# A change to a kernel

A Trainium2 kernel in Tile. Each change is traced through the code before it is run; then its result is given, and at the end why.

## The inputs

The reference program's inputs, by name, type and shape:

~~~text
x: float32 [6250, 256]
src: int32 [100000]
dst: int32 [100000]
edge_attr_64: float32 [100000, 64]
L0_gnn_We: float32 [64, 256]
L0_gnn_be: float32 [256]
L0_gnn_W1: float32 [256, 256]
L0_gnn_b1: float32 [256]
L0_gnn_W2: float32 [256, 256]
L0_gnn_b2: float32 [256]
L0_gnn_gamma: float32 [256]
L0_gnn_beta: float32 [256]
L0_mix_ln1_w: float32 [256]
L0_mix_ln1_b: float32 [256]
L0_mix_Wx: float32 [256, 256]
L0_mix_bx: float32 [256]
L0_mix_Wq: float32 [32, 32]
L0_mix_Wk: float32 [32, 32]
L0_mix_Wv: float32 [32, 32]
L0_mix_Wo: float32 [256, 256]
L0_mix_bo: float32 [256]
L0_mix_ln2_w: float32 [256]
L0_mix_ln2_b: float32 [256]
L0_mix_W1: float32 [1024, 256]
L0_mix_b1: float32 [1024]
L0_mix_W2: float32 [256, 1024]
L0_mix_b2: float32 [256]
L0_ffn_W_gat: float32 [256, 16]
L0_ffn_att_src: float32 [4, 4]
L0_ffn_att_dst: float32 [4, 4]
L0_ffn_b_gat: float32 [16]
L0_ffn_ln_gamma: float32 [16]
L0_ffn_ln_beta: float32 [16]
L0_ffn_W1: float32 [4, 256, 512]
L0_ffn_b1: float32 [4, 512]
L0_ffn_W2: float32 [4, 512, 256]
L0_ffn_b2: float32 [4, 256]
L0_ffn_edge_index: int32 [2, 131072]
~~~

## The kernel

This version passes the check below. Parts that the changes do not touch are left out, as marked.

~~~python
from contextlib import ExitStack
import concourse.bass as bass
import concourse.tile as tile
from concourse import mybir
from concourse.masks import make_identity
from concourse._compat import with_exitstack
F32 = mybir.dt.float32
BF = mybir.dt.bfloat16
I32 = mybir.dt.int32
AF = mybir.ActivationFunctionType
OP = mybir.AluOpType
AX = mybir.AxisListType
PSUM = bass.MemoryType.PSUM
DRAM = bass.MemoryType.DRAM
P = 128
D = 256
KD = D // P
EDIM = 64
MH = 1024
MC = MH // P
NX = 4
XH = 512
XC = XH // P
NH = 4
NC16 = NH * NX
ROW = NC16 + NH
KHI = 64
KEYS = KHI * P
EPS = 1e-5
BIG = 1e30
GW = 4
EG = 8
HALF = EG // 2
AHEAD = 2
HG = 8
KEYBIT = 1 << 29
CW = 64
SURE = 12 * CW * P
@with_exitstack
def gps_layer_kernel(ctx: ExitStack, tc: tile.TileContext, a: dict, out: bass.AP):
    nc = tc.nc
    N = a["x"].shape[0]
    NQ = a["eaQ"].shape[0]
    NE = a["gat_dst"].shape[0]
    NT = (N + P - 1) // P
    NG = (NT + GW - 1) // GW
    NU = NQ * EG
    NUE = a["srcT"].shape[1]
    assert NUE % 2 == 0 and NU - EG < NUE <= NU
    CG = NE // P
    assert NE % P == 0 and NT <= KHI and N <= KEYS
    def rows(t):
        return min(P, N - t * P)
    def group(g):
        t0 = g * GW
        nt = min(GW, NT - t0)
        return t0, nt, min(GW * P, N - t0 * P)
    def parts(t0, nt):
        full = sum(rows(t0 + i) == P for i in range(nt))
        got = [(P, 0, full)] if full else []
        if full < nt:
            got.append((rows(t0 + full), full, 1))
        return got
    const = ctx.enter_context(tc.tile_pool(name="const", bufs=1))
    dram = ctx.enter_context(tc.tile_pool(name="scratch", bufs=1, space=DRAM))
    psum = ExitStack()
    general = [psum.enter_context(tc.tile_pool(name="psum", bufs=5, space=PSUM))]
    pmsg = psum.enter_context(tc.tile_pool(name="pmsg", bufs=1, space=PSUM))
    pwin = psum.enter_context(tc.tile_pool(name="pwin", bufs=1, space=PSUM))
    def bank(name):
        return general[0].tile([P, 512], F32, tag="bank", name=name)
    ident = const.tile([P, P], F32, name="ident")
    make_identity(nc, ident)
    jmp = const.tile([P, P], F32, name="jmp")
    nc.gpsimd.iota(jmp, pattern=[[1, P]], base=0, channel_multiplier=-1, allow_small_or_imprecise_dtypes=True)
    below = const.tile([P, P], F32, name="below")
    nc.vector.tensor_scalar(below, jmp, 0.0, None, op0=OP.is_lt)
    above = const.tile([P, P], F32, name="above")
    nc.vector.tensor_scalar(above, jmp, 0.0, None, op0=OP.is_gt)
    iotaf = const.tile([P, P], F32, name="iotaf")
    nc.gpsimd.iota(iotaf, pattern=[[1, P]], base=0, channel_multiplier=0, allow_small_or_imprecise_dtypes=True)
    iotah = const.tile([P, P], F32, name="iotah")
# ... lines 83 to 86 left out
    pcol = const.tile([P, 1], F32, name="pcol")
    nc.gpsimd.iota(pcol, pattern=[[1, 1]], base=0, channel_multiplier=1, allow_small_or_imprecise_dtypes=True)
    ones = const.tile([P, P], F32, name="ones")
    nc.vector.memset(ones, 1.0)
    eps = const.tile([P, 1], F32, name="eps")
    nc.vector.memset(eps, EPS)
    blocks = const.tile([P, P], F32, name="blocks")
# ... lines 94 to 96 left out
    def load(name, shape, pool=const, eng=None):
        t = pool.tile(shape, a[name].dtype, name="w_" + name)
        src = a[name]
        if len(shape) == 3 and len(src.shape) == 2:
            src = src.rearrange("(k p) n -> p k n", p=P)
        (eng or nc.sync).dma_start(t, src)
        return t
    def load_row(name, n, r=P):
        t = const.tile([r, n], F32, name="r_" + name)
        src = a[name]
        nc.sync.dma_start(t, bass.AP(tensor=src.tensor, offset=src.offset, ap=[[0, r], [1, n]]))
        return t
    def load(name, shape, pool=const, eng=None):
        t = pool.tile(shape, a[name].dtype, name="w_" + name)
        src = a[name]
        if len(shape) == 3 and len(src.shape) == 2:
            src = src.rearrange("(k p) n -> p k n", p=P)
        (eng or nc.scalar).dma_start(t, src)
        return t
    def load_row(name, n, pool=const, col0=0):
        t = pool.tile([P, n], F32, name="r_" + name)
        src = a[name]
        nc.scalar.dma_start(t, bass.AP(tensor=src.tensor, offset=src.offset, ap=[[0, P], [1, n]]))
        return t
    tab_all = const.tile([P, NT, ROW], F32, name="tab_all")
    adst_all = const.tile([P, NT, 8], F32, name="adst_all")
    gate = const.tile([P, NT, NX], F32, name="gate")
    has = const.tile([P, KHI], F32, name="has")
    start_i = const.tile([P, KHI], I32, name="start_i")
    end_i = const.tile([P, KHI], I32, name="end_i")
    live = const.tile([P, 1], I32, name="live")
    hif = const.tile([P, CG], BF, name="hif")
    lof = const.tile([P, CG], BF, name="lof")
    xn_d = dram.tile([N, D], F32, name="xn_d")
    xb_d = dram.tile([N, D], F32, name="xb_d")
    xmT_d = dram.tile([NG, P, KD, GW * P], F32, name="xmT_d")
    x1_d = dram.tile([N, D], F32, name="x1_d")
    xlT_d = dram.tile([NG, P, KD, GW * P], F32, name="xlT_d")
    tab_d = dram.tile([N, ROW], F32, name="tab_d")
    late_d = dram.tile([N + P, D], F32, name="late_d")
    st_d = dram.tile([NE + P, 8], F32, name="st_d")
    srt_d = dram.tile([NE], I32, name="srt_d")
    sum_d = dram.tile([NE, ROW + NH], F32, name="sum_d")
    y_d = dram.tile([NG, P, NX, GW, D], F32, name="y_d")
    def layernorm(pool, src, dst, t0, nt):
        st = pool.tile([P, GW, 6], F32, tag="ln_st", name="ln_st")
        mv = pool.tile([P, GW, 2], F32, tag="ln_mv", name="ln_mv")
        rs = pool.tile([P, GW], F32, tag="ln_rs", name="ln_rs")
# ... lines 145 to 153 left out
    def transpose_group(src, t0, nt, evict):
        for k in range(KD):
            ps = bank("tr")
            for i in range(nt):
                r = rows(t0 + i)
                nc.tensor.transpose(ps[:, i * P:i * P + r], src[:r, i, k * P:(k + 1) * P], ident[:r, :r])
            evict(k, ps)
    def node_rows(ap, t0, r, f, n):
        b = (t0 + f) * P
        return ap[b:b + (n - 1) * P + r, :].rearrange("(t p) d -> p t d", p=r)
    def load_nodes(pool, tag, ap, t0, nt, bufs=None):
        t = pool.tile([P, GW, D], F32, tag=tag, name=tag, bufs=bufs)
        for r, f, n in parts(t0, nt):
            nc.sync.dma_start(t[:r, f:f + n, :], node_rows(ap, t0, r, f, n))
        return t
    res = ctx.enter_context(ExitStack())
    eb = res.enter_context(tc.tile_pool(name="edge_b", bufs=1))
    with tc.tile_pool(name="pa", bufs=4) as pa:
        be = load_row("be", D, eb)
        for g in range(NG):
            t0, nt, cols = group(g)
            xt = load_nodes(pa, "xt", a["x"], t0, nt)
            xn = pa.tile([P, GW, D], F32, tag="xn", name="xn")
# ... lines 177 to 182 left out
    WIN = P // 2
    srcI = eb.tile([P, NUE], I32, name="srcI")
    nc.scalar.dma_start(srcI, a["srcT"])
    we = eb.tile([P, D], F32, name="we")
    for h in range(2):
        nc.scalar.dma_start(we[h * EDIM:(h + 1) * EDIM, :], a["We"])
    rel = eb.tile([P, NU], F32, name="rel")
    early = ExitStack()
    ep = early.enter_context(tc.tile_pool(name="edge_p", bufs=1))
    dstI = ep.tile([P, NUE], I32, name="dstI")
    nc.scalar.dma_start(dstI, a["dstT"])
    base = ep.tile([P, NU], F32, name="base")
    nc.gpsimd.iota(base, pattern=[[WIN, NQ], [0, EG]], base=-WIN, channel_multiplier=0,
                   allow_small_or_imprecise_dtypes=True)
    dstF = ep.tile([P, NU], F32, name="dstF")
# ... lines 198 to 200 left out
    late = ep.tile([P, NU], F32, name="late")
# ... lines 202 to 206 left out
    anyp = ep.tile([P, 1], F32, name="anyp")
    nc.vector.tensor_reduce(anyp, late, AX.X, OP.add)
    with tc.tile_pool(name="zero", bufs=1) as zp:
        ZW = 2048
        zf = zp.tile([P, ZW], F32, name="zf")
# ... lines 212 to 217 left out
    def tile_ok(u):
        return HALF <= u < NUE
    def edge_half(ea, i):
        s, h, j = i // 4, i // 2 % 2, i % 2
        c = (2 * s + j) * P
        return ea[h * EDIM:(h + 1) * EDIM, c:c + P], we[h * EDIM:(h + 1) * EDIM, :]
    def gather_src(xg, u):
        nc.gpsimd.indirect_dma_start(
            out=xg, out_offset=None, in_=xb_d[:, :],
            in_offset=bass.IndirectOffsetOnAxis(ap=srcI[:, u:u + 1], axis=0))
    pa_ = bank("any")
    nc.tensor.matmul(pa_[0:1, 0:1], anyp, ones[:, 0:1], start=True, stop=True)
    anyi = ep.tile([1, 1], I32, name="anyi")
    nc.vector.tensor_copy(anyi, pa_[0:1, 0:1])
    n_late = nc.values_load(anyi[0:1, 0:1], min_val=0, max_val=NU * P)
    with tc.If(n_late > 0):
        with tc.tile_pool(name="late", bufs=2) as lp:
            todump = lp.tile([P, NU], F32, name="todump", bufs=1)
            nc.vector.tensor_scalar(todump, dstF, -1.0, float(N), op0=OP.mult, op1=OP.add)
            nc.vector.tensor_scalar(todump, todump, pcol, None, op0=OP.add)
            for q in range(NQ):
                ea = lp.tile([P, HALF * P], F32, tag="ea", name="ea")
                nc.sync.dma_start(ea, a["eaQ"][q])
                for i in range(EG):
# ... lines 242 to 244 left out
                    xg = lp.tile([P, D], F32, tag="xg", name="xg")
# ... lines 246 to 249 left out
                    m = lp.tile([P, D], F32, tag="m", name="m")
# ... lines 251 to 254 left out
                    S = lp.tile([P, P], F32, tag="S", name="S")
                    nc.vector.tensor_scalar(S, pt[:, :P], dstF[:, u:u + 1], None, op0=OP.is_equal)
                    B = lp.tile([P, P], F32, tag="B", name="B")
                    nc.vector.tensor_tensor(B, S, below, OP.mult)
                    cnt = lp.tile([P, 1], F32, tag="cnt", name="cnt")
# ... lines 260 to 263 left out
                    idx = lp.tile([P, 1], I32, tag="idx", name="idx")
# ... lines 265 to 267 left out
                    ag = lp.tile([P, D], F32, tag="ag", name="ag")
# ... lines 269 to 275 left out
    resid = res.enter_context(tc.tile_pool(name="resid", bufs=1))
# ... lines 277 to 280 left out
    bdq = resid.tile([P, P], F32, name="bdq")
    bdkv = resid.tile([P, 2, P], F32, name="bdkv")
# ... lines 283 to 311 left out
    wmid = resid.tile([P, KD, D], F32, name="wmid")
    kmx = resid.tile([P, KD, NG], F32, name="kmx")
    kmax = resid.tile([P, KD], F32, name="kmax")
    kmr = resid.tile([P, KD, P], F32, name="kmr")
    kva = resid.tile([P, KD, P + 1], F32, name="kva")
    rk = res.enter_context(tc.tile_pool(name="rank_b", bufs=1))
    assert CG == 1024 and NE == P * CG and N <= KEYS == 1 << 13
    keys = [rk.tile([P, CG], F32, name=f"key{i}") for i in range(2)]
    with tc.tile_pool(name="split", bufs=1) as sp:
        si = sp.tile([P, CG], I32, name="si")
        nc.scalar.dma_start(si, a["gat_src"].rearrange("(p c) -> p c", p=P))
        nc.vector.tensor_scalar(si, si, float(N - 1), None, op0=OP.min)
        di = sp.tile([P, CG], I32, name="di")
        nc.scalar.dma_start(di, a["gat_dst"].rearrange("(p c) -> p c", p=P))
        nc.vector.tensor_scalar(di, di, float(KEYS - 1), None, op0=OP.min)
        ti = sp.tile([P, CG], I32, name="ti")
# ... lines 328 to 333 left out
    pi = rk.tile([P, 1], I32, name="pi")
    nc.vector.tensor_copy(pi, pcol)
    bits = rk.tile([P, 7], F32, name="bits")
    for j in range(7):
        bi = rk.tile([P, 1], I32, name=f"bi{j}")
        nc.vector.tensor_scalar(bi, pi, j, 1, op0=OP.logical_shift_right, op1=OP.bitwise_and)
        nc.vector.tensor_copy(bits[:, j:j + 1], bi)
    sg = rk.tile([P, 7], F32, name="sg")
    nc.vector.tensor_scalar(sg, bits, -2.0, 1.0, op0=OP.mult, op1=OP.add)
    nsg = rk.tile([P, 1], F32, name="nsg")
    nc.vector.tensor_scalar(nsg, sg[:, 0:1], -1.0, None, op0=OP.mult)
    turn = rk.tile([P, 7], F32, name="turn")
# ... lines 346 to 348 left out
        def stage(x, y, d):
            xv = x.rearrange("p (b t d) -> p b t d", t=2, d=d)
            yv = y.rearrange("p (b t d) -> p b t d", t=2, d=d)
            nc.vector.tensor_tensor(yv[:, :, 0, :], xv[:, :, 0, :], xv[:, :, 1, :], OP.min)
            nc.vector.tensor_tensor(yv[:, :, 1, :], xv[:, :, 0, :], xv[:, :, 1, :], OP.max)
        def swap(x, y):
            for h in range(2):
                ps = bank("srt")
                for b in range(4):
                    c = (4 * h + b) * P
                    nc.tensor.transpose(ps[:, b * P:(b + 1) * P], x[:, c:c + P], ident)
                nc.scalar.activation(y[:, h * 512:(h + 1) * 512], ps[:, :512], AF.Copy)
# ... lines 361 to 395 left out
    pd = res.enter_context(tc.tile_pool(name="pd", bufs=2))
    zs, hms = {}, {}
    def first_mix(g):
        t0, nt, cols = group(g)
        xn = load_nodes(pd, "xn", xn_d, t0, nt)
        y = pd.tile([P, GW, D], F32, tag="y", name="y")
        layernorm(pd, xn, y, t0, nt)
        yT = pd.tile([P, KD, GW * P], F32, tag="chT", name="yT", bufs=4)
# ... lines 404 to 406 left out
        xm = pd.tile([P, KD, GW * P], F32, tag="xm", name="xm", bufs=2)
# ... lines 408 to 418 left out
    def load_xm(g, cols):
        xm = pd.tile([P, KD, GW * P], F32, tag="xm", name="xm", bufs=2)
        nc.sync.dma_start(xm[:, :, :cols], xmT_d[g, :, :, :cols])
        return xm
    def k_rows():
        nc.vector.tensor_reduce(kmax, kmx, AX.X, OP.max)
        pr = bank("kmr")
        for o in range(KD):
            nc.tensor.matmul(pr[:, o * P:(o + 1) * P], kmax[:, o:o + 1].to_broadcast([P, P]), ident,
                             start=True, stop=True)
        nc.vector.tensor_copy(kmr, pr[:, :KD * P].rearrange("p (k c) -> p k c", k=KD))
        yield 2
    def second_mix(g):
        t0, nt, cols = group(g)
        xm = load_xm(g, cols)
        ek = pd.tile([P, GW, D], F32, tag="y", name="ek").rearrange("p t (k c) -> p t k c", k=KD)
        va = pd.tile([P, GW, KD, P + 1], F32, tag="va", name="va", bufs=1)
# ... lines 436 to 459 left out
    def mid_weights():
        for o in range(KD):
            rd = pd.tile([P, 1], F32, tag="rd", name="rd")
            nc.vector.reciprocal(rd, kva[:, o, P:P + 1])
            kn = pd.tile([P, P], F32, tag="kn", name="kn")
# ... lines 465 to 467 left out
            knT = pd.tile([P, P], F32, tag="knT", name="knT")
# ... lines 469 to 473 left out
    def third_mix(g):
        t0, nt, cols = group(g)
        xm = load_xm(g, cols)
        xn = load_nodes(pd, "xn", xn_d, t0, nt)
        hm = pd.tile([P, GW, D], F32, tag="hm", name="hm")
        hms[g] = hm, xn
        for i in range(nt):
# ... lines 481 to 485 left out
            mx = pd.tile([P, 8], F32, tag="qmx", name="qmx")
            nc.vector.tensor_reduce(mx[:r], pv[:r], AX.X, OP.max)
            q = pd.tile([P, 8, 32], F32, tag="q", name="q", bufs=3)
            nc.vector.tensor_tensor(q[:r], pv[:r], mx[:r].unsqueeze(2).to_broadcast([r, 8, 32]), OP.subtract)
            nc.scalar.activation(q[:r], q[:r], AF.Exp)
            sm = pd.tile([P, 8], F32, tag="qsm", name="qsm")
# ... lines 492 to 498 left out
            qT = pd.tile([P, KD, P], F32, tag="qT", name="qT", bufs=3)
# ... lines 500 to 506 left out
        y = pd.tile([P, GW, D], F32, tag="y", name="y")
        layernorm(pd, hm, y, t0, nt)
        yT = pd.tile([P, KD, GW * P], F32, tag="chT", name="yT", bufs=4)
# ... lines 510 to 512 left out
        hT = pd.tile([P, MC, GW * P], F32, tag="hT", name="hT", bufs=1)
# ... lines 514 to 527 left out
    def graph_mlp(g):
        t0, nt, cols = group(g)
# ... lines 530 to 533 left out
        zT = pd.tile([P, KD, GW * P], F32, tag="chT", name="zT", bufs=4)
        transpose_group(z, t0, nt, lambda k, ps: nc.scalar.activation(zT[:, k, :cols], ps[:, :cols], AF.Copy))
        yield 2 * nt
        h1 = pd.tile([P, KD, GW * P], F32, tag="chT", name="h1", bufs=4)
# ... lines 538 to 562 left out
        y = pd.tile([P, GW, D], F32, tag="y", name="y")
        layernorm(pd, v, y, t0, nt)
        lT = pd.tile([P, KD, GW * P], F32, tag="chT", name="lT", bufs=4)
# ... lines 566 to 576 left out
        for r, f, n in pts:
            s = (slice(0, r), slice(t0 + f, t0 + f + n))
            pr_ = pd.tile([P, GW, NC16], F32, tag="pr", name="pr_")
# ... lines 580 to 603 left out
    WORK = (6 + 2 + 6 + 8 + 2 + 32 + 2 + 4 + 4 + 2 + 1) * NT
    ew = res.enter_context(tc.tile_pool(name="edge_w", bufs=3))
    def sums(g):
        t0, nt, cols = group(g)
        z = load_nodes(ew, "z", xn_d, t0, nt)
        zl = load_nodes(ew, "zl", late_d, t0, nt, bufs=1)
        for r, f, n in parts(t0, nt):
            s = (slice(0, r), slice(f, f + n))
            nc.vector.tensor_add(z[s], z[s], zl[s])
        zs[g] = z
    def add_sums(pw, k, p0, p1):
        if not 0 <= k < NT:
            return
        p1 = min(p1, rows(k))
        if p0 < p1:
            z = zs[k // GW]
            nc.vector.tensor_add(z[p0:p1, k % GW, :], z[p0:p1, k % GW, :], pw[p0:p1, :D])
    def block(q):
        ea = ew.tile([P, HALF * P], F32, tag="ea", name="ea")
        nc.sync.dma_start(ea, a["eaQ"][q])
        S = ew.tile([P, EG, P], F32, tag="S", name="S", bufs=2)
        slots = iotaf if q % 2 else iotah
        nc.vector.tensor_tensor(S, slots.unsqueeze(1).to_broadcast([P, EG, P]),
                                rel[:, q * EG:(q + 1) * EG].unsqueeze(2).to_broadcast([P, EG, P]), OP.is_equal)
        return ea, S
    def gather_four(u):
        xg = ew.tile([P, HALF, D], F32, tag="xg", name="xg", bufs=AHEAD + 1)
        for j in range(HALF):
            if tile_ok(u + j):
                gather_src(xg[:, j, :], u + j)
        return xg
    def block_messages(q, ea, xgs):
        ms = {}
        for s in range(2):
# ... lines 638 to 641 left out
            ps = pmsg.tile([P, HALF, D], F32, tag="msg", name="msg")
# ... lines 643 to 645 left out
            m = ew.tile([P, HALF, D], F32, tag="m", name="m", bufs=3)
# ... lines 647 to 650 left out
    def block_sums(q, S, ms):
        pw = pwin.tile([P, 512], F32, tag="win", name="win")
        todo = [i for i in range(EG) if tile_ok(q * EG + i)]
        for i in todo:
            nc.tensor.matmul(pw[:, :D], S[:, i, :], ms[i // 4][:, i % 4, :],
                             start=i == todo[0], stop=i == todo[-1])
        if q % 2:
            add_sums(pw, q // 2, 0, P)
        else:
            add_sums(pw, q // 2 - 1, P // 2, P)
            add_sums(pw, q // 2, 0, P // 2)
# ... lines 662 to 666 left out
    done, blocked, before = 0, None, None
    for u in heads[:AHEAD]:
        xgs[u] = gather_four(u)
    gathered = min(AHEAD, len(heads))
# ... lines 671 to 685 left out
        before = (q, S, ms) if q < NQ else None
# ... lines 687 to 696 left out
    for _ in sorting:
        pass
    srcS = rk.tile([P, CG], I32, name="srcS")
    nc.vector.tensor_scalar(srcS, keys[0].bitcast(I32), KEYS - 1, None, op0=OP.bitwise_and)
    nc.sync.dma_start(srt_d.rearrange("(p c) -> p c", p=P), srcS)
    firstd = rk.tile([P, 1], I32, name="firstd")
    nc.vector.tensor_scalar(firstd, keys[0].bitcast(I32)[:, 0:1], 13, KEYS - 1,
                            op0=OP.logical_shift_right, op1=OP.bitwise_and)
    nc.vector.tensor_scalar(live, firstd, float(N), None, op0=OP.is_lt)
    res.close()
    psum.close()
    general[0] = ctx.enter_context(tc.tile_pool(name="psum2", bufs=8, space=PSUM))
    ROWM = ROW + NH
    chunks = [(o, CW) for o in range(0, SURE, CW * P)] + [(o, CW // 2) for o in range(SURE, NE, CW // 2 * P)]
    sec = ctx.enter_context(ExitStack())
    pe = sec.enter_context(tc.tile_pool(name="pe", bufs=1))
    pc = sec.enter_context(tc.tile_pool(name="pc", bufs=3))
    srcs = pe.tile([P, CG], I32, name="srcs")
# ... lines 715 to 718 left out
    car = [pe.tile([ROW, 1], F32, name=f"car{i}") for i in range(3)]
    for c, v in zip(car, (0.0, -BIG, 0.0)):
        nc.vector.memset(c, v)
    def gather_rows(o, w):
        G = pc.tile([P, w, ROWM], F32, tag=f"G{w}", name="G", bufs=6 if w == CW else 3)
        for c in range(w):
            nc.gpsimd.indirect_dma_start(
                out=G[:, c, :ROW], out_offset=None, in_=tab_d[:, :],
                in_offset=bass.IndirectOffsetOnAxis(ap=srcs[:, place[o] + c:place[o] + c + 1], axis=0))
        return G
    def carried(T, DD, k, op0, op1, before):
        ps = bank("cT")
        nc.tensor.transpose(ps[:k, :P], T[:, :k], ident)
        nc.tensor.transpose(ps[:k, P:2 * P], DD[:, :k], ident)
        td = pc.tile([ROW, 2 * P], F32, tag="td", name="td")
        nc.vector.tensor_copy(td[:k, :], ps[:k, :2 * P])
        run = pc.tile([ROW, P + 1], F32, tag="run", name="run")
        nc.vector.tensor_copy(run[:k, 0:1], before[:k, :])
        nc.vector.tensor_tensor_scan(run[:k, 1:], td[:k, P:], td[:k, :P], before[:k, :], op0=op0, op1=op1)
        nc.vector.tensor_copy(before[:k, :], run[:k, P:P + 1])
        pb = bank("cB")
        nc.tensor.transpose(pb[:, :k], run[:k, :P], ident[:k, :k])
        cr = pc.tile([P, ROW], F32, tag="cr", name="cr")
        nc.vector.tensor_copy(cr[:, :k], pb[:, :k])
        return cr
    def attend(o, w, G):
        A = pc.tile([P, w, 8], F32, tag=f"A{w}", name="A")
        nc.sync.dma_start(A, st_d[o:o + w * P, :].rearrange("(p w) k -> p w k", p=P))
        def tl(name, *shape):
            return pc.tile([P] + list(shape), F32, tag=f"{name}{w}", name=name, bufs=2)
        keep = tl("keep", w)
        nc.vector.tensor_scalar(keep, A[:, :, NH], -1.0, 1.0, op0=OP.mult, op1=OP.add)
        nb = tl("nb", w)
        nc.vector.tensor_scalar(nb, A[:, :, NH], -BIG, None, op0=OP.mult)
        nf = tl("nf", 1)
        nc.vector.tensor_reduce(nf, keep, AX.X, OP.min)
        nfb = tl("nfb", 1)
        nc.vector.tensor_scalar(nfb, nf, BIG, -BIG, op0=OP.mult, op1=OP.add)
        T = tl("T", ROW)
        DD = tl("DD", ROW)
        S = tl("S", ROW, w)
        for h in range(NH):
            nc.vector.tensor_tensor_scan(S[:, h, :], keep, A[:, :, h], 0.0, op0=OP.mult, op1=OP.add)
        nc.vector.tensor_copy(T[:, :NH], S[:, :NH, w - 1])
        nc.vector.tensor_copy(DD[:, :NH], nf.to_broadcast([P, NH]))
        ca = carried(T, DD, NH, OP.mult, OP.add, car[0])
        for h in range(NH):
            nc.vector.tensor_tensor_scan(S[:, h, :], keep, A[:, :, h], ca[:, h:h + 1], op0=OP.mult, op1=OP.add)
        ee = tl("ee", NH, w)
        nc.vector.tensor_add(ee, G[:, :, NC16:ROW].rearrange("p c h -> p h c"), S[:, :NH, :])
        nc.vector.scalar_tensor_tensor(ee, ee, 0.2, ee, op0=OP.mult, op1=OP.max)
        for h in range(NH):
            nc.vector.tensor_tensor_scan(S[:, h, :], nb, ee[:, h, :], -BIG, op0=OP.add, op1=OP.max)
        T2 = tl("T2", NH)
        nc.vector.tensor_copy(T2, S[:, :NH, w - 1])
        D2 = tl("D2", NH)
        nc.vector.tensor_copy(D2, nfb.to_broadcast([P, NH]))
        cm = carried(T2, D2, NH, OP.add, OP.max, car[1])
        M = tl("M", NH, w + 1)
        nc.vector.tensor_copy(M[:, :, 0], cm[:, :NH])
        for h in range(NH):
            nc.vector.tensor_tensor_scan(M[:, h, 1:], nb, ee[:, h, :], cm[:, h:h + 1], op0=OP.add, op1=OP.max)
        nc.vector.tensor_copy(G[:, :, ROW:].rearrange("p c h -> p h c"), M[:, :, 1:])
        dk = tl("dk", NH, w)
        nc.vector.tensor_sub(dk, M[:, :, :w], M[:, :, 1:])
        dl = tl("dl", NH)
        nc.vector.tensor_sub(dl, M[:, :, 0], M[:, :, w])
        nc.vector.tensor_scalar(dk, dk, 0.0, None, op0=OP.min)
        nc.vector.tensor_scalar(dl, dl, 0.0, None, op0=OP.min)
        nc.scalar.activation(dk, dk, AF.Exp)
        nc.scalar.activation(dl, dl, AF.Exp)
        nc.vector.tensor_tensor(dk, dk, keep.unsqueeze(1).to_broadcast([P, NH, w]), OP.mult)
        nc.vector.tensor_scalar(dl, dl, nf, None, op0=OP.mult)
        nc.vector.tensor_sub(ee, ee, M[:, :, 1:])
        nc.scalar.activation(ee, ee, AF.Exp)
# ... lines 794 to 797 left out
        head = [c // NX for c in range(NC16)] + list(range(NH))
        for c in range(ROW):
            nc.vector.tensor_tensor_scan(S[:, c, :], dk[:, head[c], :], G[:, :, c], 0.0, op0=OP.mult, op1=OP.add)
        nc.vector.tensor_copy(T, S[:, :, w - 1])
        nc.vector.tensor_copy(DD[:, :NC16].rearrange("p (h e) -> p h e", h=NH),
                              dl.unsqueeze(2).to_broadcast([P, NH, NX]))
        nc.vector.tensor_copy(DD[:, NC16:ROW], dl)
        cs = carried(T, DD, ROW, OP.mult, OP.add, car[2])
        for c in range(ROW):
            nc.vector.tensor_tensor_scan(G[:, :, c], dk[:, head[c], :], G[:, :, c], cs[:, c:c + 1],
                                         op0=OP.mult, op1=OP.add)
        nc.sync.dma_start(sum_d[o:o + w * P, :].rearrange("(p w) k -> p w k", p=P), G)
    def places():
        hist = bank("hist")
        iotar = ph.tile([P, P, HG], BF, name="iotar")
        nc.vector.tensor_copy(iotar, iotaf.unsqueeze(2).to_broadcast([P, P, HG]))
        for c0 in range(0, CG, HG):
            lo = phw.tile([P, P, HG], BF, tag="oh_lo", name="oh_lo")
            nc.vector.tensor_tensor(lo, iotar, lof[:, c0:c0 + HG].unsqueeze(1).to_broadcast([P, P, HG]),
                                    OP.is_equal)
            hi = phw.tile([P, KHI, HG], BF, tag="oh_hi", name="oh_hi")
            nc.vector.tensor_tensor(hi, iotar[:, :KHI, :],
                                    hif[:, c0:c0 + HG].unsqueeze(1).to_broadcast([P, KHI, HG]), OP.is_equal)
            for i in range(HG):
                nc.tensor.matmul(hist[:KHI, :P], hi[:, :, i], lo[:, :, i],
                                 start=c0 + i == 0, stop=c0 + i == CG - 1)
        hs = ph.tile([KHI, P], F32, name="hs")
        nc.vector.tensor_copy(hs, hist[:KHI, :P])
        inc = ph.tile([KHI, P], F32, name="inc")
        nc.vector.tensor_tensor_scan(inc, ones[:KHI, :], hs, 0.0, op0=OP.mult, op1=OP.add)
        off = bank("off")
        nc.tensor.matmul(off[:KHI, 0:1], above[:KHI, :KHI], inc[:, P - 1:P], start=True, stop=True)
        offs = ph.tile([KHI, 1], F32, name="offs")
        nc.vector.tensor_copy(offs, off[:KHI, 0:1])
        start = ph.tile([KHI, P], F32, name="start")
        nc.vector.tensor_sub(start, inc, hs)
        nc.vector.tensor_scalar(start, start, offs, None, op0=OP.add)
        tp = bank("tp")
        nc.tensor.transpose(tp[:, :KHI], start, ident[:KHI, :KHI])
        nc.tensor.transpose(tp[:, P:P + KHI], hs, ident[:KHI, :KHI])
        stT = ph.tile([P, KHI], F32, name="stT")
        nc.vector.tensor_copy(stT, tp[:, :KHI])
        degT = ph.tile([P, KHI], F32, name="degT")
        nc.vector.tensor_copy(degT, tp[:, P:P + KHI])
        nc.vector.tensor_scalar(has, degT, 1.0, None, op0=OP.min)
        last = ph.tile([P, KHI], F32, name="last")
        nc.vector.tensor_add(last, stT, degT)
        nc.vector.scalar_tensor_tensor(end_i, last, -1.0, has, op0=OP.add, op1=OP.mult)
        dump = ph.tile([P, 1], F32, name="dump")
        nc.vector.tensor_scalar(dump, pcol, float(NE), None, op0=OP.add)
        gap = ph.tile([P, KHI], F32, name="gap")
        nc.vector.tensor_scalar(gap, stT, dump, None, op0=OP.subtract)
        nc.vector.tensor_mul(gap, gap, has)
        nc.vector.tensor_scalar(start_i, gap, dump, None, op0=OP.add)
    def experts():
        w1s, w2s = [], []
        for e in range(NX):
            w1e = pfw.tile([P, KD, XH], F32, name=f"ew1_{e}")
            nc.sync.dma_start(w1e, a["eW1"][e].rearrange("(k p) n -> p k n", p=P))
            w1s.append(w1e)
            w2e = pfw.tile([P, XC, D], F32, name=f"ew2_{e}")
            nc.sync.dma_start(w2e, a["eW2"][e].rearrange("(k p) n -> p k n", p=P))
            w2s.append(w2e)
        b1 = load("eb1", [P, NX * XC], pfw, nc.sync)
        b2 = pfw.tile([P, NX, D], F32, name="b2")
        nc.sync.dma_start(b2, bass.AP(tensor=a["eb2"].tensor, offset=a["eb2"].offset, ap=[[0, P], [D, NX], [1, D]]))
        for g in range(NG):
            t0, nt, cols = group(g)
            lT = pf.tile([P, KD, GW * P], F32, tag="lT", name="lT")
            nc.sync.dma_start(lT[:, :, :cols], xlT_d[g, :, :, :cols])
            for e in range(NX):
                hT = pf.tile([P, XC, GW * P], F32, tag="hT", name="hT")
                for c in range(XC):
                    ps = bank("e1")
                    for k in range(KD):
                        nc.tensor.matmul(ps[:, :cols], w1s[e][:, k, c * P:(c + 1) * P], lT[:, k, :cols],
                                         start=k == 0, stop=k == KD - 1)
                    nc.scalar.activation(hT[:, c, :cols], ps[:, :cols], AF.Gelu,
                                         bias=b1[:, e * XC + c:e * XC + c + 1])
                yo = pf.tile([P, GW, D], F32, tag="yo", name="yo", bufs=3)
                for i in range(nt):
                    r = rows(t0 + i)
                    ps = bank("e2")
                    for c in range(XC):
                        nc.tensor.matmul(ps[:r, :D], hT[:, c, i * P:i * P + r], w2s[e][:, c, :],
                                         start=c == 0, stop=c == XC - 1)
                    nc.vector.tensor_add(yo[:r, i, :], ps[:r, :D], b2[:r, e, :])
                for r, f, n in parts(t0, nt):
                    nc.sync.dma_start(y_d[g, :r, e, f:f + n, :], yo[:r, f:f + n, :])
                yield
    with tc.tile_pool(name="pfw", bufs=1) as pfw, tc.tile_pool(name="pf", bufs=2) as pf, \
            tc.tile_pool(name="ph", bufs=1) as ph, tc.tile_pool(name="phw", bufs=2) as phw:
        sure = chunks[:SURE // (CW * P)]
        work = experts()
        places_after, scatter_after = 0, 3
        got = {}
        for j, (o, w) in enumerate(sure):
            got[o] = gather_rows(o, w)
            if j == places_after:
                places()
            if j == scatter_after:
                for t in range(NT):
                    r = rows(t)
                    nc.gpsimd.indirect_dma_start(
                        out=st_d[:, :], out_offset=bass.IndirectOffsetOnAxis(ap=start_i[:r, t:t + 1], axis=0),
                        in_=adst_all[:r, t, :], in_offset=None)
            if j >= scatter_after:
                for o2 in [x for x in got if x < o]:
                    attend(o2, w, got.pop(o2))
            for _ in range(-(-NX * NG // len(sure))):
                next(work, None)
        for _ in work:
            pass
        for o2 in list(got):
            attend(o2, CW, got.pop(o2))
    for i, (o, w) in enumerate(chunks[len(sure):]):
        p = o // CG
        n_here = nc.values_load(live[p:p + 1, 0:1], min_val=0, max_val=1)
        with tc.If(n_here > 0):
            attend(o, w, gather_rows(o, w))
    sec.close()
    with tc.tile_pool(name="pg", bufs=1) as pg, tc.tile_pool(name="py", bufs=5) as py:
        ys = {}
        def load_y(g):
            t0, nt, cols = group(g)
            y = py.tile([P, NX, GW, D], F32, tag="y", name="y")
            for r, f, n in parts(t0, nt):
                nc.sync.dma_start(y[:r, :, f:f + n, :], y_d[g, :r, :, f:f + n, :])
            ac = py.tile([P, GW, D], F32, tag="ac", name="ac")
            for r, f, n in parts(t0, nt):
                nc.sync.dma_start(ac[:r, f:f + n, :], node_rows(x1_d, t0, r, f, n))
            ys[g] = y, ac
        gm = pg.tile([P, NT, ROWM], F32, name="gm")
# ... lines 931 to 938 left out
        def tl(name, k):
            return pg.tile([P, NT, k], F32, name=name)
# ... lines 941 to 944 left out
        no = pg.tile([P, NT], F32, name="no")
# ... lines 946 to 968 left out
        def by_row(x, row, op):
            nc.vector.tensor_tensor(x, x, row.unsqueeze(1).to_broadcast([P, NT, NC16]), op)
        def by_node(x, col, op, k):
            nc.vector.tensor_tensor(x, x, col.unsqueeze(2).to_broadcast([P, NT, k]), op)
        nc.vector.tensor_add(sc, sc, s2)
        by_row(sc, b_gat, OP.add)
        mean = pg.tile([P, NT], F32, name="mean")
# ... lines 976 to 979 left out
        var = pg.tile([P, NT], F32, name="var")
        nc.vector.tensor_reduce(var, s2, AX.X, OP.add)
        nc.scalar.activation(var, var, AF.Sqrt, bias=eps, scale=1.0 / NC16)
# ... lines 983 to 992 left out
        bt = pg.tile([P, NT], F32, name="bt")
# ... lines 994 to 1017 left out
def layout(x, src, dst, edge_attr_64, **w):
# ... lines 1019 to 1023 left out
    def cols(v):
        return v.reshape(-1, P).T
    E = np.asarray(dst).size
    NQ = -(-(E + EG // 2 * P) // (EG * P))
    def edges(v, pad):
        full = np.full(((EG // 2 + -(-E // P)) * P,), pad, np.asarray(v).dtype)
        full[EG // 2 * P:EG // 2 * P + E] = np.asarray(v)
        return full.reshape(-1, P).T
# ... lines 1032 to 1035 left out
    got = {
        "x": np.asarray(x), "srcT": edges(src, 0), "dstT": edges(dst, -1), "eaQ": ea,
        "We": gnn["We"], "be": gnn["be"][None], "gW1": gnn["W1"], "gb1": cols(gnn["b1"]),
        "gW2": gnn["W2"], "gb2": gnn["b2"][None], "gamma": gnn["gamma"], "beta": gnn["beta"],
        "ln1_w": cols(mix["ln1_w"]), "ln1_b": cols(mix["ln1_b"]), "WxT": mix["Wx"].T, "bx": cols(mix["bx"]),
        "WqT": mix["Wq"].T, "WkT": mix["Wk"].T, "WvT": mix["Wv"].T, "WoT": mix["Wo"].T, "bo": mix["bo"][None],
# ... lines 1042 to 1049 left out
def program(arrays):
    import concourse.bacc as bacc
    nc = bacc.Bacc("TRN2", target_bir_lowering=False, num_devices=1)
    aps = {k: nc.dram_tensor(f"in_{k}", v.shape, mybir.dt.from_np(v.dtype), kind="ExternalInput").ap()
           for k, v in arrays.items()}
    out = nc.dram_tensor("out", arrays["x"].shape, F32, kind="ExternalOutput").ap()
    with tile.TileContext(nc) as tc:
        gps_layer_kernel(tc, aps, out)
    return nc
def kernel(**inputs):
    from concourse.bass_utils import run_bass_kernel_spmd
    arrays = layout(**inputs)
    nc = program(arrays)
    r = run_bass_kernel_spmd(nc, [{f"in_{k}": v for k, v in arrays.items()}], core_ids=[0])
    return r.results[0]["out"]
~~~

## The check

Each version is built for the chip and then run in the instruction-level simulator with its race detector on. The run must end, and the outputs must be finite and agree with the reference within bounds. A version can fail by a data race, a semaphore race, a deadlock, NaN or inf, wrong values, a read of memory that it has not written, or a refusal by the build. The simulator fills memory that was never written with NaN and refuses most reads of bytes that still belong to an earlier tile. Tile gives a tile its slot at its first write; tiles of one tag take their slots in the order in which the code first writes them, while other ready work may be reordered; a deadlock over slots is found when the kernel is built.

## Change 1, to the kernel above

~~~diff
--- before.py
+++ after.py
@@ -727,6 +727,7 @@
                 in_offset=bass.IndirectOffsetOnAxis(ap=srcs[:, place[o] + c:place[o] + c + 1], axis=0))
         return G
     def carried(T, DD, k, op0, op1, before):
+        yield
         ps = bank("cT")
         nc.tensor.transpose(ps[:k, :P], T[:, :k], ident)
         nc.tensor.transpose(ps[:k, P:2 * P], DD[:, :k], ident)
@@ -736,52 +737,59 @@
         nc.vector.tensor_copy(run[:k, 0:1], before[:k, :])
         nc.vector.tensor_tensor_scan(run[:k, 1:], td[:k, P:], td[:k, :P], before[:k, :], op0=op0, op1=op1)
         nc.vector.tensor_copy(before[:k, :], run[:k, P:P + 1])
+        yield
         pb = bank("cB")
         nc.tensor.transpose(pb[:, :k], run[:k, :P], ident[:k, :k])
         cr = pc.tile([P, ROW], F32, tag="cr", name="cr")
         nc.vector.tensor_copy(cr[:, :k], pb[:, :k])
         return cr
-    def attend(o, w, G):
+    def tl(name, w, *shape, bufs=2):
+        return pc.tile([P] + list(shape), F32, tag=f"{name}{w}", name=name, bufs=bufs)
+    def prepare(o, w):
         A = pc.tile([P, w, 8], F32, tag=f"A{w}", name="A")
         nc.sync.dma_start(A, st_d[o:o + w * P, :].rearrange("(p w) k -> p w k", p=P))
-        def tl(name, *shape):
-            return pc.tile([P] + list(shape), F32, tag=f"{name}{w}", name=name, bufs=2)
-        keep = tl("keep", w)
+        keep = tl("keep", w, w, bufs=6)
         nc.vector.tensor_scalar(keep, A[:, :, NH], -1.0, 1.0, op0=OP.mult, op1=OP.add)
-        nb = tl("nb", w)
+        nb = tl("nb", w, w, bufs=6)
         nc.vector.tensor_scalar(nb, A[:, :, NH], -BIG, None, op0=OP.mult)
-        nf = tl("nf", 1)
+        nf = tl("nf", w, 1, bufs=6)
         nc.vector.tensor_reduce(nf, keep, AX.X, OP.min)
-        nfb = tl("nfb", 1)
+        ad = tl("ad", w, NH, w, bufs=6)
+        for h in range(NH):
+            nc.vector.tensor_tensor_scan(ad[:, h, :], keep, A[:, :, h], 0.0, op0=OP.mult, op1=OP.add)
+        T = tl("T1", w, NH)
+        nc.vector.tensor_copy(T, ad[:, :, w - 1])
+        DD = tl("D1", w, NH)
+        nc.vector.tensor_copy(DD, nf.to_broadcast([P, NH]))
+        ca = yield from carried(T, DD, NH, OP.mult, OP.add, car[0])
+        for h in range(NH):
+            nc.vector.tensor_tensor_scan(ad[:, h, :], keep, A[:, :, h], ca[:, h:h + 1], op0=OP.mult, op1=OP.add)
+        ready[o] = keep, nb, nf, ad
+    def attend(o, w, G):
+        keep, nb, nf, ad = ready.pop(o)
+        nfb = tl("nfb", w, 1)
         nc.vector.tensor_scalar(nfb, nf, BIG, -BIG, op0=OP.mult, op1=OP.add)
-        T = tl("T", ROW)
-        DD = tl("DD", ROW)
-        S = tl("S", ROW, w)
-        for h in range(NH):
-            nc.vector.tensor_tensor_scan(S[:, h, :], keep, A[:, :, h], 0.0, op0=OP.mult, op1=OP.add)
-        nc.vector.tensor_copy(T[:, :NH], S[:, :NH, w - 1])
-        nc.vector.tensor_copy(DD[:, :NH], nf.to_broadcast([P, NH]))
-        ca = carried(T, DD, NH, OP.mult, OP.add, car[0])
-        for h in range(NH):
-            nc.vector.tensor_tensor_scan(S[:, h, :], keep, A[:, :, h], ca[:, h:h + 1], op0=OP.mult, op1=OP.add)
-        ee = tl("ee", NH, w)
-        nc.vector.tensor_add(ee, G[:, :, NC16:ROW].rearrange("p c h -> p h c"), S[:, :NH, :])
+        T = tl("T", w, ROW)
+        DD = tl("DD", w, ROW)
+        S = tl("S", w, ROW, w)
+        ee = tl("ee", w, NH, w)
+        nc.vector.tensor_add(ee, G[:, :, NC16:ROW].rearrange("p c h -> p h c"), ad)
         nc.vector.scalar_tensor_tensor(ee, ee, 0.2, ee, op0=OP.mult, op1=OP.max)
         for h in range(NH):
             nc.vector.tensor_tensor_scan(S[:, h, :], nb, ee[:, h, :], -BIG, op0=OP.add, op1=OP.max)
-        T2 = tl("T2", NH)
+        T2 = tl("T2", w, NH)
         nc.vector.tensor_copy(T2, S[:, :NH, w - 1])
-        D2 = tl("D2", NH)
+        D2 = tl("D2", w, NH)
         nc.vector.tensor_copy(D2, nfb.to_broadcast([P, NH]))
-        cm = carried(T2, D2, NH, OP.add, OP.max, car[1])
-        M = tl("M", NH, w + 1)
+        cm = yield from carried(T2, D2, NH, OP.add, OP.max, car[1])
+        M = tl("M", w, NH, w + 1)
         nc.vector.tensor_copy(M[:, :, 0], cm[:, :NH])
         for h in range(NH):
             nc.vector.tensor_tensor_scan(M[:, h, 1:], nb, ee[:, h, :], cm[:, h:h + 1], op0=OP.add, op1=OP.max)
         nc.vector.tensor_copy(G[:, :, ROW:].rearrange("p c h -> p h c"), M[:, :, 1:])
-        dk = tl("dk", NH, w)
+        dk = tl("dk", w, NH, w)
         nc.vector.tensor_sub(dk, M[:, :, :w], M[:, :, 1:])
-        dl = tl("dl", NH)
+        dl = tl("dl", w, NH)
         nc.vector.tensor_sub(dl, M[:, :, 0], M[:, :, w])
         nc.vector.tensor_scalar(dk, dk, 0.0, None, op0=OP.min)
         nc.vector.tensor_scalar(dl, dl, 0.0, None, op0=OP.min)
@@ -802,27 +810,38 @@
         nc.vector.tensor_copy(DD[:, :NC16].rearrange("p (h e) -> p h e", h=NH),
                               dl.unsqueeze(2).to_broadcast([P, NH, NX]))
         nc.vector.tensor_copy(DD[:, NC16:ROW], dl)
-        cs = carried(T, DD, ROW, OP.mult, OP.add, car[2])
+        cs = yield from carried(T, DD, ROW, OP.mult, OP.add, car[2])
         for c in range(ROW):
             nc.vector.tensor_tensor_scan(G[:, :, c], dk[:, head[c], :], G[:, :, c], cs[:, c:c + 1],
                                          op0=OP.mult, op1=OP.add)
         nc.sync.dma_start(sum_d[o:o + w * P, :].rearrange("(p w) k -> p w k", p=P), G)
+    ready = {}
     def places():
         hist = bank("hist")
+        half = CG // 2
         iotar = ph.tile([P, P, HG], BF, name="iotar")
         nc.vector.tensor_copy(iotar, iotaf.unsqueeze(2).to_broadcast([P, P, HG]))
-        for c0 in range(0, CG, HG):
+        for c0 in range(0, half, HG // 2):
+            cs = [c0, half + c0]
             lo = phw.tile([P, P, HG], BF, tag="oh_lo", name="oh_lo")
-            nc.vector.tensor_tensor(lo, iotar, lof[:, c0:c0 + HG].unsqueeze(1).to_broadcast([P, P, HG]),
-                                    OP.is_equal)
             hi = phw.tile([P, KHI, HG], BF, tag="oh_hi", name="oh_hi")
-            nc.vector.tensor_tensor(hi, iotar[:, :KHI, :],
-                                    hif[:, c0:c0 + HG].unsqueeze(1).to_broadcast([P, KHI, HG]), OP.is_equal)
-            for i in range(HG):
-                nc.tensor.matmul(hist[:KHI, :P], hi[:, :, i], lo[:, :, i],
-                                 start=c0 + i == 0, stop=c0 + i == CG - 1)
+            pair = lambda f: f.rearrange("p (b c) -> p b c", b=2)[:, :, c0:c0 + HG // 2]
+            for oh, f, n in ((lo, lof, P), (hi, hif, KHI)):
+                nc.vector.tensor_tensor(
+                    oh.rearrange("p k (b c) -> p k b c", b=2), iotar[:, :n].rearrange("p k (b c) -> p k b c", b=2),
+                    pair(f).unsqueeze(1).to_broadcast([P, n, 2, HG // 2]), OP.is_equal)
+            for i in range(HG // 2):
+                for b in range(2):
+                    nc.tensor.matmul(hist[b * KHI:(b + 1) * KHI, :P], hi[:, :, b * HG // 2 + i],
+                                     lo[:, :, b * HG // 2 + i], start=c0 + i == 0, stop=c0 + i == half - 1)
+        both = ph.tile([P, P], F32, name="both")
+        nc.vector.tensor_copy(both, hist[:, :P])
+        fold = ph.tile([P, KHI], F32, name="fold")
+        nc.vector.tensor_add(fold, ident[:, :KHI], ident[:, KHI:])
+        ph_ = bank("hsum")
+        nc.tensor.matmul(ph_[:KHI, :P], fold, both, start=True, stop=True)
         hs = ph.tile([KHI, P], F32, name="hs")
-        nc.vector.tensor_copy(hs, hist[:KHI, :P])
+        nc.vector.tensor_copy(hs, ph_[:KHI, :P])
         inc = ph.tile([KHI, P], F32, name="inc")
         nc.vector.tensor_tensor_scan(inc, ones[:KHI, :], hs, 0.0, op0=OP.mult, op1=OP.add)
         off = bank("off")
@@ -861,60 +880,93 @@
         b1 = load("eb1", [P, NX * XC], pfw, nc.sync)
         b2 = pfw.tile([P, NX, D], F32, name="b2")
         nc.sync.dma_start(b2, bass.AP(tensor=a["eb2"].tensor, offset=a["eb2"].offset, ap=[[0, P], [D, NX], [1, D]]))
+        def first(g, e, lT):
+            t0, nt, cols = group(g)
+            hT = pf.tile([P, XC, GW * P], F32, tag="hT", name="hT")
+            for c in range(XC):
+                ps = bank("e1")
+                for k in range(KD):
+                    nc.tensor.matmul(ps[:, :cols], w1s[e][:, k, c * P:(c + 1) * P], lT[:, k, :cols],
+                                     start=k == 0, stop=k == KD - 1)
+                nc.scalar.activation(hT[:, c, :cols], ps[:, :cols], AF.Gelu,
+                                     bias=b1[:, e * XC + c:e * XC + c + 1])
+            return hT
+        def second(g, e, hT):
+            t0, nt, cols = group(g)
+            yo = pf.tile([P, GW, D], F32, tag="yo", name="yo", bufs=3)
+            for i in range(nt):
+                r = rows(t0 + i)
+                ps = bank("e2")
+                for c in range(XC):
+                    nc.tensor.matmul(ps[:r, :D], hT[:, c, i * P:i * P + r], w2s[e][:, c, :],
+                                     start=c == 0, stop=c == XC - 1)
+                nc.vector.tensor_add(yo[:r, i, :], ps[:r, :D], b2[:r, e, :])
+            for r, f, n in parts(t0, nt):
+                nc.sync.dma_start(y_d[g, :r, e, f:f + n, :], yo[:r, f:f + n, :])
+        last = None
         for g in range(NG):
-            t0, nt, cols = group(g)
             lT = pf.tile([P, KD, GW * P], F32, tag="lT", name="lT")
-            nc.sync.dma_start(lT[:, :, :cols], xlT_d[g, :, :, :cols])
+            nc.sync.dma_start(lT[:, :, :group(g)[2]], xlT_d[g, :, :, :group(g)[2]])
             for e in range(NX):
-                hT = pf.tile([P, XC, GW * P], F32, tag="hT", name="hT")
-                for c in range(XC):
-                    ps = bank("e1")
-                    for k in range(KD):
-                        nc.tensor.matmul(ps[:, :cols], w1s[e][:, k, c * P:(c + 1) * P], lT[:, k, :cols],
-                                         start=k == 0, stop=k == KD - 1)
-                    nc.scalar.activation(hT[:, c, :cols], ps[:, :cols], AF.Gelu,
-                                         bias=b1[:, e * XC + c:e * XC + c + 1])
-                yo = pf.tile([P, GW, D], F32, tag="yo", name="yo", bufs=3)
-                for i in range(nt):
-                    r = rows(t0 + i)
-                    ps = bank("e2")
-                    for c in range(XC):
-                        nc.tensor.matmul(ps[:r, :D], hT[:, c, i * P:i * P + r], w2s[e][:, c, :],
-                                         start=c == 0, stop=c == XC - 1)
-                    nc.vector.tensor_add(yo[:r, i, :], ps[:r, :D], b2[:r, e, :])
-                for r, f, n in parts(t0, nt):
-                    nc.sync.dma_start(y_d[g, :r, e, f:f + n, :], yo[:r, f:f + n, :])
+                now = g, e, first(g, e, lT)
                 yield
+                if last is not None:
+                    second(*last)
+                yield
+                last = now
+        second(*last)
+        yield
+    def scatter_starts():
+        for t in range(NT):
+            r = rows(t)
+            nc.gpsimd.indirect_dma_start(
+                out=st_d[:, :], out_offset=bass.IndirectOffsetOnAxis(ap=start_i[:r, t:t + 1], axis=0),
+                in_=adst_all[:r, t, :], in_offset=None)
     with tc.tile_pool(name="pfw", bufs=1) as pfw, tc.tile_pool(name="pf", bufs=2) as pf, \
-            tc.tile_pool(name="ph", bufs=1) as ph, tc.tile_pool(name="phw", bufs=2) as phw:
+            tc.tile_pool(name="ph", bufs=1) as ph, tc.tile_pool(name="phw", bufs=2) as phw, \
+            tc.manual_schedule(engines={mybir.EngineType.PE, mybir.EngineType.DVE, mybir.EngineType.Activation,
+                                mybir.EngineType.Pool}):
         sure = chunks[:SURE // (CW * P)]
         work = experts()
-        places_after, scatter_after = 0, 3
-        got = {}
-        for j, (o, w) in enumerate(sure):
-            got[o] = gather_rows(o, w)
-            if j == places_after:
-                places()
-            if j == scatter_after:
-                for t in range(NT):
-                    r = rows(t)
-                    nc.gpsimd.indirect_dma_start(
-                        out=st_d[:, :], out_offset=bass.IndirectOffsetOnAxis(ap=start_i[:r, t:t + 1], axis=0),
-                        in_=adst_all[:r, t, :], in_offset=None)
-            if j >= scatter_after:
-                for o2 in [x for x in got if x < o]:
-                    attend(o2, w, got.pop(o2))
-            for _ in range(-(-NX * NG // len(sure))):
-                next(work, None)
-        for _ in work:
-            pass
-        for o2 in list(got):
-            attend(o2, CW, got.pop(o2))
+        AFTER, GBUFS = 3, 6
+        rows_of = {o: gather_rows(o, w) for o, w in sure[:AFTER]}
+        places()
+        scatter_starts()
+        rows_of.update((o, gather_rows(o, w)) for o, w in sure[AFTER:GBUFS])
+        gathered = GBUFS
+        FIRST, EACH = 24, 8.6
+        due = [FIRST + 2 if j < AFTER else FIRST + 10 + EACH * (j - AFTER) for j in range(len(sure))]
+        prepared, attended, active, finished, turn = 0, 0, [], 0, 0
+        preparing = None
+        while True:
+            more = next(work, True) is None
+            turn += 1
+            if not more and attended == len(sure) and not active:
+                break
+            if preparing is None and prepared < min(finished + 5, len(sure)) and turn >= FIRST:
+                preparing = prepare(*sure[prepared])
+            if preparing is not None and next(preparing, True) is True:
+                preparing = None
+                prepared += 1
+            before = len(active)
+            active = [x for x in active if next(x, True) is None]
+            finished += before - len(active)
+            if attended < prepared and len(active) < 2 and (turn >= due[attended] or not more):
+                o, w = sure[attended]
+                active.append(attend(o, w, rows_of.pop(o)))
+                attended += 1
+            while gathered < min(finished + GBUFS, len(sure)):
+                rows_of[sure[gathered][0]] = gather_rows(*sure[gathered])
+                gathered += 1
     for i, (o, w) in enumerate(chunks[len(sure):]):
         p = o // CG
         n_here = nc.values_load(live[p:p + 1, 0:1], min_val=0, max_val=1)
         with tc.If(n_here > 0):
-            attend(o, w, gather_rows(o, w))
+            G = gather_rows(o, w)
+            for _ in prepare(o, w):
+                pass
+            for _ in attend(o, w, G):
+                pass
     sec.close()
     with tc.tile_pool(name="pg", bufs=1) as pg, tc.tile_pool(name="py", bufs=5) as py:
         ys = {}
~~~

### Trace

**Step 1. Inventory.**
- `carried` becomes a generator. It yields before `ps = bank("cT")` and again before `pb = bank("cB")`. It uses tags `td`, `run`, `cr` (pool `pc`, 3 buffers) and tag `bank` (8).
- `tl` now takes `w` and `bufs`. `prepare` is the split-off first part of `attend`: tag A, then `keep`, `nb`, `nf`, `ad` with 6 buffers, `T1` and `D1` with 2, and `car[0]`.
- `attend` takes `keep, nb, nf, ad` from `ready` and yields through `car[1]` and `car[2]`.
- `places` splits the histogram over PSUM partitions 0-63 and 64-127, then folds it with `fold` and `both`.
- `experts` is split into `first` and `second`, one step apart. Tags are `hT` (2), `lT` (2) and `yo` (3).
- The driver issues PE, DVE, Activation and Pool work under `manual_schedule`, with up to one `prepare` and two `attend` in flight.
- The conditional tail drains both generators inside `tc.If`.

**Step 2. Generator protocol.** Does `yield from` return the `cr` tile? `carried` ends with `return cr`, so `ca`, `cm` and `cs` receive it. Bare yields give None. `next(preparing, True) is True` therefore marks only the end, and `next(x, True) is None` keeps only unfinished attends. `ready[o]` is set before `prepared += 1`, and an attend starts only under `attended < prepared`.

**Step 3. Carry order.** Can chunk j+1 read `car[1]` before chunk j updates it? At most one attend is appended per turn, at the end of `active`, and all advance by one yield per turn. Attend j is thus always at least one segment ahead. Its `tensor_copy(before[:k, :], run[:k, P:P + 1])` is issued earlier on DVE, and Tile tracks the dependency. The same holds for `car[2]`. `car[0]` is touched by a single `prepare` at a time.

**Step 4. `run`, 3 buffers.** It is written in one turn and read by the `cB` transpose in the next. With `prepare`, attend j and attend j+1, each holds one at most. Every run written at turn t is read when its owner advances at t+1. When a new run is written, at most two other runs are unread, so the one three back has been released. `td` and `ps` live inside one segment. `cr` is written after the last yield and its readers follow before any further yield, so three buffers suffice there too.

**Step 5. Two-buffer attend tags.** Attend j+2 starts only when `len(active) < 2`, after attend j has issued everything. `S`, `ee`, `M`, `dk`, `dl`, `T`, `DD`, `T2`, `D2` have at most two live tiles, and `nfb` is consumed in the first segment. `T` is first written by `tensor_copy(T, S[:, :, w - 1])`, and every column of `DD` that `carried` reads is written by the two copies. Lines 794 to 797 of `attend` are left out.

**Step 6. Six-buffer tags.** `prepared < min(finished + 5, len(sure))` gives first trip index 0, a middle trip with finished = 4 index at most 8, last index 11. Live tiles are finished to finished+4, five of six. For G, chunks 0 to 5 are gathered first; chunk 6 needs finished ≥ 1, when G of chunk 0 has its final store issued. Pool then waits for that store on the sync queue, which is outside the manual engines and needs nothing later from Pool. No cycle results.

**Step 7. First turns and ending.** At turn 24 `prepare(0)` reaches its first yield, at 25 its second, and at 26 it ends. `due[0]` is 26, so attend 0 is appended then and advances at 27. When `work` is exhausted, `more` is False, `due` is bypassed, and the loop continues until attended is 12 and `active` is empty. It terminates. Before it, Pool holds three gathers, the scatters waiting on `start_i`, then three gathers. `places` needs none of these gathers, so its DVE and PE order cannot wait on Pool.

**Step 8. Expert buffers.** Trip n writes hT n while hT n-1 is unread; `second(*last)` then reads n-1. Trip n+1 reuses the slot of n-1, whose readers are already issued. The last pair is covered by the trailing `second(*last)`. `lT` is read only by `first`. The loop over `sure` no longer sets a pace, but every yield is drained.

**Step 9. Histogram.** `half` = 512 and c0 runs 0, 4, ..., 508. The pair view is [P, 2, 4], columns c0..c0+3 and 512+c0..; `b * HG // 2 + i` is 4b+i, matching. Each column is counted once. Start fires at c0+i = 0, stop at 511. Do the two open groups clear each other's bits? Outputs occupy quadrants 0-1 and 2-3 of one bank. The Trainium skill's PSUM page says `first_mm` clears only the bank × quadrants written, and groups in different quadrants are independent. Output start 64 with 64 columns is a legal column tile. Both use one full row tile, so the row-tile collision does not arise.

**Step 10. Fold.** `fold[p, k]` is 1 where p = k or p = k+64. Hence `fold.T @ both` is [64, 128], the sum of the halves, with integer counts up to 131072. All 128 rows of `hist[:, :P]` have been written. `ident` slices share start partition 0. The one-hot operands have three free dimensions on DVE, which fits the 3-D patterns that the DVE operand page gives.

**Step 11. Space.** Taking NT = 64, bytes per partition:
- const: printed tiles about 17,250.
- pe: about 4,110.
- pc: G 46,080; A 9,216; keep and nb 4,608; ad 9,216; S 15,360; ee, M, dk 9,344; td, run, cr 4,992; small tiles about 1,900; together about 100,700.
- pfw 36,928; pf 36,864; ph about 5,400; phw 6,144.

The sum is about 207,400 against about 212,800 usable. The margin is around 5 KiB, with a few constant tiles unseen (in lines 283 to 311). Nothing printed exceeds the limit.

**Step 12. Names.** `turn` and `gathered` are rebound after sorting and edge work have ended. The later `def tl(name, k)` rebinds `tl` after the last attend has been traced. `ready` exists before the first `prepare`. The local `cs` list in `places` is unused. In the tail, `prepare` and `attend` are drained inside the same `If`; a skipped chunk leaves every `car` untouched, as before.

**Step 13. DRAM order.** The scatter of `st_d` is traced before every `A` load, and `sum_d` stores precede the final loads. Tile tracks both pairs.

**Step 14. Weighing.** No fault is found. The riskiest new access is `run` shared by three interleaved generators under fixed engine order. It closes because each generator executes the `cB` transpose on its very next advance. The two-quadrant histogram closes on the per-quadrant clearing. Space is the remaining doubt. The forecast is a pass.

Verdict before the run: it passes the check (chance of passing: 82 in 100).

### Result

The version passed the check. It also gave the right result on a Trainium2 chip.

## Why change 1 passed

A near version deadlocked:

~~~text
DeadlockException: Deadlock detected!
Tile lT_40765 (needed by I-40766, InstDMACopy from kernel.py::909) is waiting for a slot of tag 'lT' (without tag= or offset=, a tile's tag is its name) of pool 'pf' (bufs=2); all of that tag's slots are held by lT_39851, lT_40421.
Tile A_40619 (needed by I-40620, InstDMACopy from kernel.py::750) is waiting for a slot of tag 'A64' of pool 'pc' (bufs=3); all of that tag's slots are held by A_40014, A_40186, A_40500.
Tile keep_40016 (needed by I-40017, InstTensorScalarPtr from kernel.py::752) is waiting for a slot of tag 'keep64' of pool 'pc' (bufs=3); all of that tag's slots are held by keep_39177, keep_39574, keep_39906.
[cut]
~~~

From that version to this one:

~~~diff
--- before.py
+++ after.py
@@ -744,16 +744,16 @@
         nc.vector.tensor_copy(cr[:, :k], pb[:, :k])
         return cr
-    def tl(name, w, *shape):
-        return pc.tile([P] + list(shape), F32, tag=f"{name}{w}", name=name)
+    def tl(name, w, *shape, bufs=2):
+        return pc.tile([P] + list(shape), F32, tag=f"{name}{w}", name=name, bufs=bufs)
     def prepare(o, w):
         A = pc.tile([P, w, 8], F32, tag=f"A{w}", name="A")
         nc.sync.dma_start(A, st_d[o:o + w * P, :].rearrange("(p w) k -> p w k", p=P))
-        keep = tl("keep", w, w)
+        keep = tl("keep", w, w, bufs=6)
         nc.vector.tensor_scalar(keep, A[:, :, NH], -1.0, 1.0, op0=OP.mult, op1=OP.add)
-        nb = tl("nb", w, w)
+        nb = tl("nb", w, w, bufs=6)
         nc.vector.tensor_scalar(nb, A[:, :, NH], -BIG, None, op0=OP.mult)
-        nf = tl("nf", w, 1)
+        nf = tl("nf", w, 1, bufs=6)
         nc.vector.tensor_reduce(nf, keep, AX.X, OP.min)
-        ad = tl("ad", w, NH, w)
+        ad = tl("ad", w, NH, w, bufs=6)
         for h in range(NH):
             nc.vector.tensor_tensor_scan(ad[:, h, :], keep, A[:, :, h], 0.0, op0=OP.mult, op1=OP.add)
@@ -944,5 +944,5 @@
             if not more and attended == len(sure) and not active:
                 break
-            if preparing is None and prepared < len(sure) and turn >= FIRST:
+            if preparing is None and prepared < min(finished + 5, len(sure)) and turn >= FIRST:
                 preparing = prepare(*sure[prepared])
             if preparing is not None and next(preparing, True) is True:
~~~

The easiest place to break was the distance between `prepare` and `attend`. `keep`, `nb`, `nf` and `ad` are written in `prepare` but read later in `attend`. Under `tc.manual_schedule` DVE keeps the traced order, so a write placed before the reads that free its slot cannot be overtaken.

The near version had `prepared < len(sure)` and the pool's 3 buffers. Its message says `keep_40016` waits for tag `keep64` while `keep_39177`, `keep_39574` and `keep_39906` hold all slots. A hand count, not run and assuming the other driver lines were equal, gives one prepare every 3 turns from turn 24. The eighth keep then comes at turn 45. Attend 4, whose `keep` holds a slot, is added at 43 and reaches its last printed `keep` read at 46, later on the same DVE order. The waits on `A64` and `lT` are likely consequences of the stopped order.

This version has `bufs=6` and `prepared < min(finished + 5, len(sure))`. When a new prepare starts, chunks `finished` to `finished + 4` are at most five. Every older chunk has issued its whole attend, so its reads lie ahead in DVE order. Six slots hold five, and the write always finds one. The rule comes from the message and these code lines.

The trace in hindsight. The forecast was right. Step 6 decided it: "Live tiles are finished to finished+4, five of six" is the bound that the near version lacked. Step 14 ranked `run` as the riskiest access instead of these tags; its closing of `run` still holds. Recounted: attend 0 starts at turn 26, G takes 46,080 bytes, and the sum is about 207,400 with NT taken as 64, which is only the asserted upper bound. Step 11's doubt about space and unseen constant tiles is settled by the build. Step 5 left lines 794 to 797 unread, and step 13 rested on Tile tracking the DRAM pairs; the run reported no race. Step 6 did not mention tag A: its 3 slots suffice because A is read only inside `prepare`, one at a time.

To carry over. When a change splits a stage so that one generator prepares tiles another consumes under a manual engine order, check that the run-ahead bound in the driver does not exceed the buffers of every tag that crosses the split.
